# A change to a kernel

A Trainium2 kernel in raw Bass. Each change is traced through the code before it is run; then its result is given, and at the end why.

## The inputs

From the reference program:

~~~python
kernel_name = 'mk_seq_postln_d2_jaxref_r8_2b206b'
~~~

The reference program's inputs, by name, type and shape:

~~~text
L0_attn_x: float32 [32, 256, 128]
L0_attn_Q: float32 [16, 64, 128]
L0_attn_K: float32 [16, 64, 128]
L0_attn_VO: float32 [16, 128, 128]
L0_ffn_router_w: float32 [64, 128]
L0_ffn_w_gate: float32 [64, 128, 96]
L0_ffn_w_up: float32 [64, 128, 96]
L0_ffn_w_down: float32 [64, 96, 128]
L0_ffn_ws_gate_up: float32 [128, 192]
L0_ffn_ws_down: float32 [96, 128]
L1_attn_Wqkv: float32 [384, 128]
L1_attn_Wout: float32 [128, 128]
L1_attn_bout: float32 [128]
L1_ffn_w1_w: float32 [512, 128]
L1_ffn_w1_s: float32 [512]
L1_ffn_w2_w: float32 [512, 128]
L1_ffn_w2_s: float32 [512]
L1_ffn_h1_w: float32 [512, 512]
L1_ffn_h1_s: float32 [512]
L1_ffn_h2_w: float32 [512, 512]
L1_ffn_h2_s: float32 [512]
L1_ffn_w3_w: float32 [128, 512]
L1_ffn_w3_s: float32 [128]
~~~

## The kernel

This version passes the check below. Parts that the changes do not touch are left out, as marked.

~~~python
from contextlib import ExitStack
import numpy as np
import concourse.bass as bass
from concourse import mybir
F32 = mybir.dt.float32
F32R = mybir.dt.float32r
BF16 = mybir.dt.bfloat16
I32 = mybir.dt.int32
ALU = mybir.AluOpType
ACT = mybir.ActivationFunctionType
AX = mybir.AxisListType
P = 128
# ... lines 13 to 19 left out
PIECE = 512
class Signal:
    def __init__(self, nc, ctx, name, per=1, credit=0):
        self.sem = ctx.enter_context(nc.semaphore(name))
# ... lines 24 to 27 left out
def wait(engine, signal, b, k=1):
    v = signal.value(b, k)
    if isinstance(v, int) and v <= 0:
        return
    engine.wait_ge(signal.sem, v)
# ... lines 33 to 35 left out
class Order:
# ... lines 37 to 42 left out
    def link(self, instruction):
        self.n += 1
        instruction.then_inc(self.done.sem, 1)
        wait(self.engine, self.done, self.b, self.n)
    def end(self):
        assert self.n == self.done.per, (self.n, self.done.per)
def interleave(attention, mid, ffn, a, b, c, more):
    for pos in range(POSITIONS):
# ... lines 51 to 58 left out
        if a is None:
# ... lines 60 to 62 left out
def fill(attention, set_up=None):
    interleave(attention, set_up, None, 0, None if set_up is None else 0, None, True)
# ... lines 65 to 72 left out
def build(nc, A):
    NB, T, D = A["x"].shape
    H = A["vo"].shape[1] // D
    E = A["wgu"].shape[0] * 2
    KX = A["wd"].shape[2] // D
    FX = KX * P // 4
    R = A["q"].shape[0]
    DH = A["w1"].shape[1]
    KB = DH // P
    HP = H // 2
    TC = T // P
    assert (T, D, H, E, FX, TC, HP, KB) == (256, 128, 16, 64, 96, 2, 8, 4)
    GROUPS = E // 4
    PAIRS = E // 2
    with ExitStack() as ctx:
        def sb(name, shape, dt=F32):
            return ctx.enter_context(nc.sbuf_tensor(name, shape, dt))
        def bank(name):
            return ctx.enter_context(nc.psum_tensor(name, [P, 512], F32))
        def sig(name, per=1, credit=0):
            return Signal(nc, ctx, name, per, credit)
        xT_in = sb("xT_in", [P, T])
        x_res = sb("x_res", [P, TC, D])
        xh, xl = sb("xh", [P, T], F32R), sb("xl", [P, T], F32R)
        Ah, Al = sb("Ah", [P, H * D], F32R), sb("Al", [P, H * D], F32R)
# ... lines 98 to 101 left out
        negm = sb("negm", [P, 2, TC, 2], BF16)
        rden = sb("rden", [P, 2, TC])
        acc = sb("acc", [P, TC, D])
# ... lines 105 to 113 stand in the diff
        s1 = sb("s1", [P, KB])
        s2 = sb("s2", [P, KB])
        sh1 = sb("sh1", [P, KB])
# ... lines 117 to 123 stand in the diff
        ones_bf = sb("ones_bf", [P, P], BF16)
        before = sb("before", [P, P], BF16)
        headmask = sb("headmask", [P, P])
        ones = sb("ones", [P, P])
        minus_half = sb("minus_half", [P, TC])
        ln_eps = sb("ln_eps", [P, TC])
        spacer = sb("spacer", [P, 4])
        FF = sb("FF", [P, 3, KB * T])
# ... lines 132 to 138 stand in the diff
        veps = sb("veps", [P, 4, TC])
        rstd = sb("rstd", [P, 4, TC])
        x1, x2, x3 = sb("x1", [P, TC, D]), sb("x2", [P, TC, D]), sb("x3", [P, TC, D])
        x2b = sb("x2b", [P, TC, D])
        res, res_ffn = sb("res", [P, TC, D]), sb("res_ffn", [P, TC, D])
# ... lines 144 to 162 left out
        sth = sb("sth", [FX, T])
        st = sb("st", [FX, T])
        hs = sb("hs", [FX, T])
# ... lines 166 to 175 left out
        wgu_in = sb("wgu_in", [P, 4, 2 * 2 * FX])
        wd_in = sb("wd_in", [P, 2, KX * D])
        PAIR = TC * 2 * FX
        rth = a1[:, 0:PAIR].rearrange("p (c e n) -> p c e n", c=TC, e=2)
        rt = a1[:, PAIR:2 * PAIR].rearrange("p (c e n) -> p c e n", c=TC, e=2)
        rh = a3[:, 0:2 * PAIR].rearrange("p (c e n) -> p c e n", c=TC, e=4)
        rhT = kparts[:].rearrange("p a c d -> p (a c d)")
        wguh, wgul = (a[:, 0:2 * 4 * FX].rearrange("p (s n) -> p s n", s=2) for a in (a1h, a1l))
        coef8 = sb("coef8", [P, TC, 8])
        Y, G = bank("Y"), bank("G")
        S = [bank("S0"), bank("S1")]
# ... lines 187 to 192 stand in the diff
        g_ps, negm_sb = sig("g_ps", 2 * HP), sig("negm_sb", 2 * HP)
        s_ps, ex_sb = sig("s_ps", 2 * HP), sig("ex_sb", 2 * HP)
        v_ps, v_sb = sig("v_ps", 8), sig("v_sb", 8)
# ... lines 196 to 208 left out
        wo_read = sig("wo_read")
        x3_sb, x3T_ps, x3h_sb, x3l_sb = (sig(n) for n in ("x3_sb", "x3T_ps", "x3h_sb", "x3l_sb"))
# ... lines 211 to 216 stand in the diff
        rgu_ps, rth_sb, rt_sb = sig("rgu_ps", E), sig("rth_sb", E), sig("rt_sb", E, 2)
        rh_sb = sig("rh_sb", E, 4)
        rT_ps, rhT_sb = sig("rT_ps", TC * GROUPS, 2), sig("rhT_sb", TC * GROUPS, 2)
# ... lines 220 to 226 stand in the diff
        split_ld = [sig(f"split_ld{i}") for i in range(4)]
        vo_split = sig("vo_split")
        a_ps, ah_sb, al_sb = sig("a_ps"), sig("ah_sb"), sig("al_sb")
# ... lines 230 to 242 stand in the diff
        inexact_sum, low_flag = sb("inexact_sum", [P, 1]), sb("low_flag", [P, 1], I32)
        inexact_sb, low_ps, low_sb, inexact_sum_sb = (sig(n) for n in ("inexact_sb", "low_ps", "low_sb", "inexact_sum_sb"))
        block = ctx.enter_context(nc.Block())
        @block.sync
        def _(sp):
            sp.dma_start(q_in, A["q"]).then_inc(qk_ld.sem, 16)
            sp.dma_start(k_in, A["k"]).then_inc(qk_ld.sem, 16)
            sp.dma_start(xT_in[:], A["xT"][0]).then_inc(xT_ld.sem, 16)
            sp.dma_start(x_res[:], A["x"][0].rearrange("(c p) d -> p c d", p=P)).then_inc(x_ld.sem, 16)
            for i in range(4):
                sp.dma_start(stage_in[:, i, :], A["vo"][:, i * PIECE:(i + 1) * PIECE]).then_inc(vo_ld[i].sem, 16)
            for name, tile in SMALL:
                sp.dma_start(tile, A[name]).then_inc(small_ld.sem, 16)
            for name, tile in ROWS:
                sp.dma_start(tile[:], A[name].partition_broadcast(P)).then_inc(small_ld.sem, 16)
            for n, (name, c, w) in enumerate(PIECES):
                if n < 4:
                    sp.wait_ge(vo_split.sem, n + 1)
# ... lines 261 to 275 left out
            def rows(ap, b):
                if isinstance(b, int):
                    return ap[b]
                return ap[bass.ds(b, 1)].rearrange("a p d -> (a p) d")
            def step(a, b, c, more):
                if a is not None and more:
                    wait(sp, xl_sb, a)
                    sp.dma_start(xT_in[:], rows(A["xT"], a + 1)).then_inc(xT_ld.sem, 16)
                if b is not None:
                    experts_in(b)
                if a is not None and more:
                    wait(sp, comb, a, 1)
                    sp.dma_start(x_res[:], rows(A["x"], a + 1).rearrange("(c p) d -> p c d", p=P)).then_inc(x_ld.sem, 16)
                if c is not None:
# ... lines 290 to 299 left out
            wait(sp, out_st, NB - 1, 16)
        @block.gpsimd
        def _(pool):
# ... lines 303 to 323 left out
            for n, (name, c, w) in enumerate(PIECES):
                hi, lo = w_split[name]
                pool.wait_ge(split_hi.sem, n + 1)
                nc.gpsimd.tensor_tensor(lo[:, c:c + w], stage_in[:, n % 4, 0:w], hi[:, c:c + w].bitcast(F32),
                                        ALU.subtract).then_inc(split_lo.sem, 1)
            def inverse_std(b, n):
                wait(pool, var_sb[n], b)
                nc.gpsimd.tensor_tensor(veps[:, n, :], mv[:, n, :, 1], ln_eps[:], ALU.add).then_inc(veps_sb[n].sem, 1)
# ... lines 332 to 334 left out
            def low(out, full, hi, done):
                nc.gpsimd.tensor_tensor(out, full, hi.bitcast(F32), ALU.subtract).then_inc(done.sem, 1)
            def experts(b):
                on = pool.value_load(flag[0:1, 0:1], min_val=0, max_val=1)
                with pool.If(on > 0):
                    with pool.Fori(0, E // 8) as it:
                        for l in range(4):
                            wait(pool, rhi_sb, b, it * 4 + l + 1)
                            low(wgul[:, l % 2, :], wgu_in[:, l, :], wguh[:, l % 2, :], rlo_sb)
                with pool.Else():
                    pool.sem_inc(rlo_sb.sem, PAIRS)
            def mid(b, pos):
                if pos == 0:
                    inverse_std(b, 0)
                elif pos == 3:
                    wait(pool, ew_sb, b)
                    wait(pool, mask_sb, b)
                    nc.gpsimd.tensor_tensor(wm[:], ew[:], mask[:], ALU.mult).then_inc(wm_sb.sem, 1)
                elif pos == 2:
                    wait(pool, x1h_sb, b)
                    low(x1l[:], x1T[:], x1h[:], x1l_sb)
# ... lines 356 to 359 left out
                elif pos == 10:
                    wait(pool, x2h_sb, b)
                    low(x2l[:], x2T[:], x2h[:], x2l_sb)
                    for c in range(TC):
                        ins = nc.gpsimd.tensor_tensor(x2b[:, c, :], x2[:, c, :], bout[:], ALU.add)
                    ins.then_inc(x2b_sb.sem, 1)
                elif pos == 11:
                    wait(pool, kve_sb, b)
                    nc.gpsimd.tensor_tensor(kf, kmax, ke, ALU.add).then_inc(kf_sb.sem, 1)
                elif pos == 12:
                    wait(pool, qe_sb, b)
                    nc.gpsimd.tensor_tensor(qf[:], qmax[:], qe[:], ALU.add).then_inc(qf_sb.sem, 1)
                elif pos == 17:
                    inverse_std(b, 2)
            def ffn(c, pos):
                if pos == 1:
                    wait(pool, x3h_sb, c)
                    low(x3l[:], x3T[:], x3h[:], x3l_sb)
                elif 2 <= pos < 2 + KB:
                    t = slice((pos - 2) * T, (pos - 1) * T)
                    wait(pool, a1h_sb, c, pos - 1)
                    low(a1l[:, t], a1[:, t], a1h[:, t], a1l_sb)
                elif pos in (6, 7):
# ... lines 383 to 392 stand in the diff
            pool.sem_inc(rlo_sb.sem, rlo_sb.credit)
            pool.wait_ge(small_ld.sem, 16 * (len(SMALL) + len(ROWS)))
            fill(attention)
            pipeline(pool, attention, mid, ffn, NB)
        @block.tensor
        def _(pe):
            mm = nc.tensor.matmul
            def three(out, wh, wl, mh, ml):
                mm(out, wh, mh, start=True, stop=False)
                mm(out, wh, ml, start=False, stop=False)
                return mm(out, wl, mh, start=False, stop=True)
            pe.sem_inc(rT_ps.sem, rT_ps.credit)
# ... lines 405 to 419 stand in the diff
                ins.then_inc(y_ps.sem, 1)
            def guard(a, p, tc):
                wait(pe, yh_sb, a, p + 1)
                wait(pe, negm_sb, a, 2 * p + tc)
                for j in range(2):
                    c = j * T + tc * P
                    ins = mm(G[:, j * T:(j + 1) * T], yh[:, p % 2, c:c + P], xh[:], start=True, stop=True)
                ins.then_inc(g_ps.sem, 1)
            def scores(a, p, uc):
                wait(pe, yl_sb, a, p + 1)
                if p == 0:
# ... lines 431 to 438 stand in the diff
                mm(S[uc][:], xl[:, u], yh[:, p % 2, :], start=False, stop=False)
            def minus_max(a, p, uc):
                if uc == 0:
                    wait(pe, negm_sb, a, 2 * p + 2)
                for j in range(2):
                    for tc in range(TC):
                        c = j * T + tc * P
                        ins = mm(S[uc][:, c:c + P], negm[:, p % 2, tc, j:j + 1].to_broadcast([P, P]), ident_bf[:],
                                 start=False, stop=(j == 1 and tc == TC - 1))
                ins.then_inc(s_ps.sem, 1)
            def v_piece(a, n):
                uc, nb = n // 4, n % 4
                if n < 2:
                    wait(pe, ex_sb, a, 0)
                elif n < 4:
# ... lines 454 to 459 stand in the diff
            def weigh(a, p):
                wait(pe, ex_sb, a, 2 * p + 2)
                if p == 0:
                    wait(pe, v_sb, a, 8)
                for j in range(2):
# ... lines 465 to 467 left out
                    for tc in range(TC):
                        c = j * T + tc * P
                        for uc in range(TC):
                            ins = mm(O[j][:, tc * T:tc * T + D + 1], Ex[:, p % 2, uc, c:c + P], V[:, uc, h, :],
                                     start=(uc == 0), stop=(uc == TC - 1))
                    ins.then_inc(av_ps.sem, 1)
            def attention(part, a, p, more, between):
                if part == "start":
                    wait(pe, xl_sb, a)
# ... lines 477 to 508 left out
            def experts(b):
                on = pe.value_load(flag[0:1, 0:1], min_val=0, max_val=1)
                with pe.If(on > 0):
# ... lines 512 to 537 left out
                    def down(it, half):
                        g = it * 2 + half
                        for c in range(TC):
# ... lines 541 to 543 left out
                            for k in range(KX):
                                ins = mm(M[:, c * P:(c + 1) * P], rhT[:, (c * KX + k) * P:(c * KX + k + 1) * P],
                                         wd_in[:, half, k * D:(k + 1) * D], start=False, stop=False,
                                         skip_group_check=True)
# ... lines 548 to 569 left out
            def mid(b, pos):
                if pos == 0:
                    wait(pe, x1_sb, b)
                    wait(pe, wo_read, b, 0)
                    turn(M, x1).then_inc(x1T_ps.sem, 1)
# ... lines 575 to 579 left out
                elif pos == 3:
                    wait(pe, x1l_sb, b)
                    wait(pe, ew_sb, b)
                    wh, wl = w_split["wsgu"]
# ... lines 584 to 587 left out
                elif pos == 5:
# ... lines 589 to 594 left out
                    mm(M[:, 2 * E:3 * E], ones_bf[:], m1, start=False, stop=True).then_inc(cum_ps.sem, 1)
                elif pos == 6:
                    wait(pe, coef_sb, b)
                    for c in range(TC):
                        ins = mm(M[:, c * P:(c + 1) * P], hs[:, c * P:(c + 1) * P], wsd[:], start=(c == 0),
                                 stop=False, skip_group_check=True)
# ... lines 601 to 604 left out
                elif pos == 9:
                    wait(pe, x2_sb, b)
                    turn(M, x2).then_inc(x2T_ps.sem, 1)
                elif pos == 10:
                    wait(pe, x2l_sb, b)
                    wh, wl = w_split["wkv"]
                    for c in range(TC):
                        t = slice(c * P, (c + 1) * P)
                        ins = three(M[:, c * 2 * D:(c + 1) * 2 * D], x2h[:, t], x2l[:, t], wh[:], wl[:])
                    ins.then_inc(kv_ps.sem, 1)
                elif pos == 11:
                    wait(pe, kvm_sb, b)
                    wh, wl = w_split["wq"]
                    three(M[:, 0:T], wh[:], wl[:], x2h[:], x2l[:]).then_inc(q_ps.sem, 1)
                elif pos == 12:
                    wait(pe, kf_sb, b)
                    wait(pe, qm_sb, b)
                    for c in range(TC):
                        ins = mm(M[:, 0:D + 1], kf[:, c, :], vt[:, c, :], start=(c == 0), stop=(c == TC - 1))
                    ins.then_inc(kvp_ps.sem, 1)
                elif pos == 13:
                    wait(pe, kvz_sb, b)
                    wait(pe, qf_sb, b)
                    for c in range(TC):
                        ins = mm(M[:, c * 2 * D:c * 2 * D + D + G1], qf[:, c * P:(c + 1) * P], kvz[:], start=True,
                                 stop=True)
                    ins.then_inc(nd_ps.sem, 1)
                elif pos == 14:
                    wait(pe, o1_sb, b)
                    turn(M, o1).then_inc(oT_ps.sem, 1)
                elif pos == 15:
                    wait(pe, oT_sb, b)
                    for c in range(TC):
                        ins = mm(M[:, c * D:(c + 1) * D], oT[:, c * P:(c + 1) * P], wout[:], start=True, stop=True)
                    ins.then_inc(wo_ps.sem, 1)
            def ffn_products(c, pos, low):
                if pos == 0:
                    wait(pe, x3_sb, c)
                    wait(pe, w3_read, c, 0)
                    turn(F, x3).then_inc(x3T_ps.sem, 1)
                elif 1 <= pos < 1 + KB:
                    j = pos - 1
# ... lines 647 to 654 stand in the diff
                            ins = three(out, wh[:, w], wl[:, w], x3h[:], x3l[:])
                        else:
                            mm(out, wh[:, w], x3h[:], start=True, stop=False)
                            ins = mm(out, wh[:, w], x3l[:], start=False, stop=True)
                    ins.then_inc(w12_ps.sem, 1)
                elif pos in (5, 6, 8, 9):
                    n, name, mh, ml, lo, done = {
                        5: (0, "h1", a1h, a1l, a1l_sb, h1_ps), 6: (1, "h1", a1h, a1l, a1l_sb, h1_ps),
                        8: (0, "h2", a2h, a2l, a2l_sb, h2_ps), 9: (1, "h2", a2h, a2l, a2l_sb, h2_ps)}[pos]
                    if pos == 5:
                        wait(pe, a1_sb, c, KB)
                    elif pos == 6:
                        wait(pe, a2_sb, c, 1)
                    elif pos == 8:
                        wait(pe, a2_sb, c, 2)
# ... lines 670 to 696 stand in the diff
            pe.wait_ge(small_ld.sem, 16 * (len(SMALL) + len(ROWS)))
            pe.wait_ge(inexact_sb.sem, FFN_PIECES)
            for n in range(FFN_PIECES):
                ins = mm(M[:], ones_bf[:], inexact[:, n * PIECE:(n + 1) * PIECE], start=(n == 0),
# ... lines 701 to 704 left out
            with pe.If(low_on > 0):
                pipeline(pe, attention, mid, lambda c, pos: ffn_products(c, pos, True), NB)
            with pe.Else():
                pipeline(pe, attention, mid, lambda c, pos: ffn_products(c, pos, False), NB)
        @block.scalar
        def _(act):
            act_do = nc.scalar.activation
# ... lines 712 to 720 stand in the diff
                act_do(yh[:, p % 2, :], Y[:], ACT.Copy).then_inc(yh_sb.sem, 1)
            def v_copy(a, n):
# ... lines 723 to 725 left out
                uc, nb = n // 4, n % 4
                act_do(V[:, uc, 4 * nb:4 * nb + 4, 0:D], (S + O)[n % 4][:].rearrange("p (h d) -> p h d", d=D), ACT.Copy)\
                    .then_inc(v_sb.sem, 1)
            LATE = 4
            def exponentials(a, p):
                for uc in range(TC):
                    wait(act, s_ps, a, 2 * p + uc + 1)
                    wait(act, av_ps, a, 2 * p - 2)
                    act_do(Ex[:, p % 2, uc, :], S[uc][:], ACT.Exp, scale=SCALE).then_inc(ex_sb.sem, 1)
            def attention(part, a, p, more, between):
# ... lines 736 to 747 left out
                elif part == "values":
# ... lines 749 to 756 left out
                    if p == HP - 1 and more:
                        wait(act, xT_ld, a + 1, 16)
                        wait(act, s_ps, a, 2 * HP)
                        act_do(xh[:], xT_in[:], ACT.Copy).then_inc(xh_sb.sem, 1)
                else:
                    between()
            def experts(b):
                on = act.value_load(flag[0:1, 0:1], min_val=0, max_val=1)
                with act.If(on > 0):
                    def high(it, l):
                        wait(act, rw_ld[l], b, it * 16 + 16)
                        act_do(wguh[:, l % 2, :], wgu_in[:, l, :], ACT.Copy).then_inc(rhi_sb.sem, 1)
                    def tanh(it, l):
                        q = it * 4 + l
                        banks = (Y, O[1]) if l % 2 == 0 else S
                        for c in range(TC):
# ... lines 773 to 775 left out
                            act_do(rth[:, c, :, :], gate, ACT.Tanh, scale=0.5).then_inc(rth_sb.sem, 1)
# ... lines 777 to 815 left out
            def halves(full, hi, done):
                act_do(full, M[:, 0:T], ACT.Copy)
                act_do(hi, M[:, 0:T], ACT.Copy).then_inc(done.sem, 1)
            def mid(b, pos):
# ... lines 820 to 822 left out
                elif pos == 3:
                    wait(act, mask_sb, b)
                    for c in range(TC):
                        ins = act_do(ew[:, c, :], M[:, c * E:(c + 1) * E], ACT.Exp, bias=negmax[:, c:c + 1])
                    ins.then_inc(ew_sb.sem, 1)
                elif pos == 4:
                    wait(act, sgu_ps, b)
                    act_do(sth[:], M[0:FX, 0:T], ACT.Tanh, scale=0.5).then_inc(sth_sb.sem, 1)
# ... lines 831 to 836 left out
                elif pos == 11:
                    wait(act, kv_ps, b)
                    kv = M[:].rearrange("p (c n) -> p c n", c=TC)
                    act_do(kmin, kv[:, :, 0:D], ACT.Relu, scale=-1.0)
                    act_do(kmax, kv[:, :, 0:D], ACT.Relu)
                    act_do(vt[:, :, 0:D], kv[:, :, D:2 * D], ACT.Copy).then_inc(kvm_sb.sem, 1)
                    wait(act, kvm_sb, b)
                    act_do(ke, kmin, ACT.Exp, scale=-1.0).then_inc(kve_sb.sem, 1)
                elif pos == 12:
                    wait(act, q_ps, b)
                    act_do(qmin[:], M[:, 0:T], ACT.Relu, scale=-1.0)
                    act_do(qmax[:], M[:, 0:T], ACT.Relu).then_inc(qm_sb.sem, 1)
                    wait(act, qm_sb, b)
                    act_do(qe[:], qmin[:], ACT.Exp, scale=-1.0).then_inc(qe_sb.sem, 1)
                elif pos == 15:
                    wait(act, oT_ps, b)
                    act_do(oT[:], M[:, 0:T], ACT.Copy).then_inc(oT_sb.sem, 1)
            def a1_high(c, j):
                t = slice(j * T, (j + 1) * T)
                wait(act, a1_sb, c, j + 1)
                act_do(a1h[:, t], a1[:, t], ACT.Copy).then_inc(a1h_sb.sem, 1)
            def gelu(ps, out, scales, n, done):
                for j in range(2):
                    f = 2 * n + j
                    ins = act_do(out[:, f * T:(f + 1) * T], F[:, j * T:(j + 1) * T], ACT.Gelu, scale=scales[:, f:f + 1])
                ins.then_inc(done.sem, 1)
            def ffn(c, pos):
                if pos == 1:
                    wait(act, x3T_ps, c)
                    act_do(x3T[:], F[:, 0:T], ACT.Copy)
                    act_do(x3h[:], F[:, 0:T], ACT.Copy).then_inc(x3h_sb.sem, 1)
# ... lines 868 to 875 stand in the diff
                    a1_high(c, 3)
                if pos in (6, 7):
# ... lines 878 to 881 left out
                    act_do(a2h[:, 512 * n:512 * n + 512], a2[:, 512 * n:512 * n + 512], ACT.Copy).then_inc(a2h_sb.sem, 1)
                if pos in (9, 10):
# ... lines 884 to 889 stand in the diff
                    name, c, w = PIECES[n]
                    act.wait_ge(split_ld[n % 4].sem, 16 * (n // 4 + 1))
                    act_do(w_split[name][0][:, c:c + w], stage_in[:, n % 4, 0:w], ACT.Copy).then_inc(split_hi.sem, 1)
            fill(attention, high_halves)
            act.wait_ge(half_sb.sem, 4)
            pipeline(act, attention, mid, ffn, NB)
        @block.vector
        def _(dve):
            v = nc.vector
            links = Order(nc, ctx, dve, "mid_order", 9)
            ffn_links = Order(nc, ctx, dve, "ffn_order", KB)
            den_order = sig("den_order", H)
# ... lines 902 to 920 stand in the diff
            def y_low(a, p):
                wait(dve, yh_sb, a, p + 1)
                v.tensor_tensor(yl[:, p % 2, :], Y[:], yh[:, p % 2, :].bitcast(F32), ALU.subtract)\
# ... lines 924 to 929 left out
            def combine(a, h):
                wait(dve, av_ps, a, h + 1)
                o = O[h % 2][:].rearrange("p (c n) -> p c n", c=TC)
# ... lines 933 to 936 left out
                for tc in range(TC):
                    ins = v.scalar_tensor_tensor(out=acc[:, tc, :], in0=o[:, tc, 0:D], scalar=rden[:, h % 2, tc:tc + 1],
                                                 in1=(x_res if h == 0 else acc)[:, tc, :], op0=ALU.mult, op1=ALU.add)
# ... lines 940 to 949 left out
            def normalize(b, n, src, dst, done):
                wait(dve, rstd_sb[n], b)
                for c in range(TC):
                    ins = v.tensor_scalar(dst[:, c, :], src[:, c, :], mv[:, n, c, 0:1], rstd[:, n, c:c + 1],
                                          ALU.subtract, ALU.mult)
                ins.then_inc(done.sem, 1)
            def attention(part, a, p, more, between):
# ... lines 957 to 966 left out
                elif part == "values":
# ... lines 968 to 975 left out
                    if p == HP - 1 and more:
                        wait(dve, xh_sb, a + 1)
                        v.tensor_tensor(xl[:], xT_in[:], xh[:].bitcast(F32), ALU.subtract).then_inc(xl_sb.sem, 1)
# ... lines 979 to 1017 left out
            def mid(b, pos):
# ... lines 1019 to 1032 left out
                elif pos == 4:
                    wait(dve, wm_sb, b)
                    links.link(v.tensor_reduce(wsum[:], wm[:], AX.X, ALU.add))
                    links.link(v.reciprocal(wrec[:], wsum[:]))
                elif pos == 5:
# ... lines 1038 to 1040 left out
                    v.scalar_tensor_tensor(out=hs[:], in0=st[:], scalar=0.5, in1=M[0:FX, T:2 * T],
                                           op0=ALU.mult, op1=ALU.mult).then_inc(hs_sb.sem, 1)
                elif pos == 6:
# ... lines 1044 to 1049 left out
                    links.link(ins)
                    v.tensor_tensor(taken[:], tot, taken[:], ALU.add)
                    v.tensor_reduce(livemax[:], live[:], AX.X, ALU.max)
                    links.link(v.scalar_tensor_tensor(out=place[:], in0=place[:], scalar=CAPACITY, in1=wm[:],
                                                      op0=ALU.is_lt, op1=ALU.mult))
                    wait(dve, rw_ld[3], b, 0)
                    v.tensor_scalar(flag[:], livemax[:], 1.0, None, ALU.min)
                    for c in range(TC):
                        ins = v.tensor_scalar(coef[:, c, :], place[:, c, :], wrec[:, c:c + 1], 0.5, ALU.mult, ALU.mult)
                    ins.then_inc(coef_sb.sem, 1)
                elif pos == 8:
# ... lines 1061 to 1064 left out
                    v.tensor_tensor(res[:], M[:, 0:T].rearrange("p (c d) -> p c d", c=TC), x1[:], ALU.add)\
# ... lines 1066 to 1070 left out
                elif pos == 13:
                    wait(dve, kvp_ps, b)
                    v.tensor_tensor(kvz[:, 0:D], M[:, 0:D], headmask[:], ALU.mult)
                    one_each = headmask[:].rearrange("p (g e) -> p g e", e=HEAD_DIM1)[:, :, 0]
                    v.tensor_scalar(kvz[:, D:D + G1], one_each, M[:, D:D + 1], None, ALU.mult)\
                        .then_inc(kvz_sb.sem, 1)
                elif pos == 14:
                    wait(dve, nd_ps, b)
                    nd = M[:].rearrange("p (c n) -> p c n", c=TC)
                    links.link(v.tensor_scalar(den[:], nd[:, :, D:D + G1], Z_EPS, None, ALU.add))
                    links.link(v.reciprocal(dinv[:], den[:]))
                    for c in range(TC):
                        ins = v.tensor_tensor(o1[:, c, :].rearrange("p (g e) -> p g e", e=HEAD_DIM1),
                                              nd[:, c, 0:D].rearrange("p (g e) -> p g e", e=HEAD_DIM1),
                                              dinv[:, c, :].to_broadcast([P, G1, HEAD_DIM1]), ALU.mult)
                    ins.then_inc(o1_sb.sem, 1)
                elif pos == 16:
                    wait(dve, wo_ps, b)
                    wait(dve, x2b_sb, b)
                    v.tensor_tensor(res[:], M[:, 0:T].rearrange("p (c d) -> p c d", c=TC), x2b[:], ALU.add)\
                        .then_inc(wo_read.sem, 1)
                elif pos == 17:
                    wait(dve, wo_read, b)
                    spread(b, 2, res)
                    links.end()
# ... lines 1096 to 1120 stand in the diff
            def scales_ready():
                dve.wait_ge(const_sb.sem, 5)
                dve.wait_ge(small_ld.sem, 16 * (len(SMALL) + len(ROWS)))
                v.tensor_scalar(s1half[:], s1[:], 0.5, None, ALU.mult).then_inc(half_sb.sem, 1)
                v.tensor_tensor(s12half[:], s1[:], s2[:], ALU.mult).then_inc(half_sb.sem, 1)
                dve.wait_ge(half_sb.sem, 3)
                v.tensor_scalar(s12half[:], s12half[:], 0.5, None, ALU.mult).then_inc(half_sb.sem, 1)
                dve.wait_ge(half_sb.sem, 4)
            def inexact_weights(_, pos):
                n = pos - 3
                if FIRST_FFN <= n < len(PIECES):
                    name, c, w = PIECES[n]
                    m = (n - FIRST_FFN) * PIECE
                    dve.wait_ge(split_lo.sem, n + 1)
                    v.tensor_scalar(inexact[:, m:m + w], w_split[name][1][:, c:c + w].bitcast(F32), 0.0, None,
                                    ALU.not_equal).then_inc(inexact_sb.sem, 1)
            def low_halves():
                dve.wait_ge(low_ps.sem, 1)
                v.tensor_reduce(inexact_sum[:], M[:], AX.X, ALU.add).then_inc(inexact_sum_sb.sem, 1)
# ... lines 1140 to 1144 left out
            pipeline(dve, attention, mid, ffn, NB)
def kernel(**inputs):
# ... lines 1147 to 1150 left out
    nb, t, d = x.shape
    heads, rank, _ = g["L0_attn_Q"].shape
    experts, _, fx = g["L0_ffn_w_gate"].shape
    kb = g["L1_ffn_h1_w"].shape[0] // 128
    def blocks(w):
        wt = w.T
        return wt.reshape(-1, 128, wt.shape[1]).transpose(1, 0, 2)
    def by_feature(s):
        return s.reshape(-1, 128).T
    wqkv = g["L1_attn_Wqkv"]
    gate_up = np.concatenate([g["L0_ffn_w_gate"], g["L0_ffn_w_up"]], axis=2)
    arrays = {
        "x": x,
        "xT": x.transpose(0, 2, 1),
        "q": g["L0_attn_Q"].transpose(1, 0, 2).reshape(rank, heads * d),
        "k": g["L0_attn_K"].transpose(1, 0, 2).reshape(rank, heads * d),
        "vo": g["L0_attn_VO"].transpose(1, 0, 2).reshape(d, heads * d),
        "rw": g["L0_ffn_router_w"].T,
        "wgu": gate_up.reshape(experts // 2, 2, d, 2 * fx).transpose(0, 2, 1, 3).reshape(experts // 2, d, 4 * fx),
        "wd": g["L0_ffn_w_down"].reshape(experts // 4, fx * 4 // 128, 128, d).transpose(0, 2, 1, 3)
        .reshape(experts // 4, 128, -1),
        "wsgu": g["L0_ffn_ws_gate_up"],
        "wsd": g["L0_ffn_ws_down"],
        "wq": wqkv[0:d].T,
        "wkv": wqkv[d:3 * d].T,
        "wout": g["L1_attn_Wout"].T,
        "bout": g["L1_attn_bout"],
        "w1": g["L1_ffn_w1_w"].T,
# ... lines 1179 to 1190 stand in the diff
    aps = {k: nc.dram_tensor("in_" + k, a.shape, mybir.dt.from_np(a.dtype), kind="ExternalInput").ap()
           for k, a in arrays.items()}
# ... lines 1193 to 1196 left out
~~~

## The check

Each version is built for the chip and then run in the instruction-level simulator with its race detector on. The run must end, and the outputs must be finite and agree with the reference within bounds. A version can fail by a data race, a semaphore race, a deadlock, NaN or inf, wrong values, a read of memory that it has not written, or a refusal by the build. The simulator fills memory that was never written with NaN and refuses most reads of bytes that still belong to an earlier tile. The race detector takes semaphore waits and drains, with what follows from them, as order. Queue order serves between TensorE's matmuls and transposes, except in the row-tile case below; on another engine it does not order a compute instruction's write after an earlier compute instruction's read, whatever the distance. It also counts as data races, when nothing orders them, two engines on one PSUM bank and 32-partition quadrant, reads included; two matmuls from different row tiles of one tiling mode into one bank and quadrant; and two Pool instructions in which different Q7 cores both read or both write the same 16 partitions, the cores being counted from each operand's start partition. A wait on an engine's compute instruction covers its earlier compute instructions. Most reads of SBUF or PSUM bytes last written under another tensor's name are refused, padding included.

## Change 1, to the kernel above

~~~diff
--- before.py
+++ after.py
@@ -105,9 +105,8 @@
         stage_in = sb("stage_in", [P, 4, PIECE])
         w_split = {}
         for name, cols in (("w1", DH), ("w2", DH), ("h1", KB * DH), ("h2", KB * DH),
-                           ("wsgu", 2 * FX), ("wq", D), ("wkv", 2 * D)):
+                           ("w3", KB * D), ("wsgu", 2 * FX), ("wq", D), ("wkv", 2 * D)):
             w_split[name] = (sb(name + "h", [P, cols], F32R), sb(name + "l", [P, cols], F32R))
-        w3 = sb("w3", [P, KB, D])
         wsd = sb("wsd", [FX, D])
         wout = sb("wout", [P, D])
         rw = sb("rw", [P, E])
@@ -117,7 +116,7 @@
         sh2 = sb("sh2", [P, KB])
         s1half = sb("s1half", [P, KB])
         s12half = sb("s12half", [P, KB])
-        s3 = sb("s3", [P, D])
+        s3 = sb("s3", [P, 1])
         bout = sb("bout", [P, D])
         ident = sb("ident", [P, P])
         ident_bf = sb("ident_bf", [P, P], BF16)
@@ -132,7 +131,9 @@
         a1, a2, a3 = FF[:, 0, :], FF[:, 1, :], FF[:, 2, :]
         a1h, a1l = sb("a1h", [P, KB * T], F32R)[:], sb("a1l", [P, KB * T], F32R)[:]
         a2h, a2l = sb("a2h", [P, KB * T], F32R)[:], sb("a2l", [P, KB * T], F32R)[:]
-        fth = sb("fth", [P, T])
+        a3h, a3l = a2h, a2l
+        fT = sb("fT", [P, T])
+        fth = sb("fth", [P, 2, T])
         ft = sb("ft", [P, T])
         stats = sb("stats", [P, 4, TC, 6])
         mv = sb("mv", [P, 4, TC, 2])
@@ -187,6 +188,12 @@
         O = [bank("O0"), bank("O1")]
         M = bank("M")
         F = bank("F")
+        def w12_bank(c, j):
+            return S[0] if alone(c) and j % 2 else F
+        def alone(c):
+            return isinstance(c, int) and c >= NB - 2
+        def before_w12(c, j):
+            return j - 1 if alone(c) else j
         x_ld, xT_ld = sig("x_ld", 16), sig("xT_ld", 16)
         xh_sb, xl_sb = sig("xh_sb"), sig("xl_sb")
         y_ps, yh_sb, yl_sb = sig("y_ps", HP), sig("yh_sb", HP), sig("yl_sb", HP)
@@ -211,6 +218,8 @@
         w12_ps, fth_sb, a1_sb, a1h_sb, a1l_sb = (sig(n, KB) for n in ("w12_ps", "fth_sb", "a1_sb", "a1h_sb", "a1l_sb"))
         h1_ps, a2_sb, a2h_sb, a2l_sb = (sig(n, 2) for n in ("h1_ps", "a2_sb", "a2h_sb", "a2l_sb"))
         h2_ps, a3_sb = sig("h2_ps", 2), sig("a3_sb", 2)
+        a3h_sb, a3l_sb = sig("a3h_sb", 2), sig("a3l_sb", 2)
+        fT_sb, f_ps = sig("fT_sb"), sig("f_ps")
         w3_ps, w3_read, yout_sb, out_st = sig("w3_ps"), sig("w3_read"), sig("yout_sb"), sig("out_st", 16)
         rw_ld = [sig(f"rw_ld{i}", 4 * PAIRS) for i in range(4)]
         rwd_ld = [sig(f"rwd_ld{i}", 8 * GROUPS) for i in range(2)]
@@ -220,7 +229,7 @@
         rd_ps = sig("rd_ps", GROUPS, 4)
         rhi_sb, rlo_sb = sig("rhi_sb", PAIRS), sig("rlo_sb", PAIRS, 4)
         c8_sb = sig("c8_sb", 8)
-        wm_sb, res_ffn_sb = sig("wm_sb"), sig("res_ffn_sb")
+        wm_sb = sig("wm_sb")
         const_sb, half_sb, ones_sb = sig("const_sb"), sig("half_sb"), sig("ones_sb")
         small_ld, qk_ld = sig("small_ld"), sig("qk_ld")
         vo_ld = [sig(f"vo_ld{i}") for i in range(4)]
@@ -230,13 +239,12 @@
         split_hi, split_lo = sig("split_hi"), sig("split_lo")
         q_in = Ex[0:R, :, :, :].rearrange("p a b c -> p (a b c)")
         k_in = FF[0:R, 0:2, :].rearrange("p a b -> p (a b)")
-        SMALL = [("w3", w3[:]), ("wsd", wsd[:]), ("wout", wout[:]), ("rw", rw[:]), ("s1", s1[:]), ("s2", s2[:]),
+        SMALL = [("s3", s3[:]), ("wsd", wsd[:]), ("wout", wout[:]), ("rw", rw[:]), ("s1", s1[:]), ("s2", s2[:]),
                  ("sh1", sh1[:]), ("sh2", sh2[:])]
-        ROWS = [("s3", s3), ("bout", bout)]
+        ROWS = [("bout", bout)]
         PIECES = [(name, c, min(PIECE, w_split[name][0].shape[1] - c))
-                  for name in ("wsgu", "wkv", "wq", "w1", "w2", "h1", "h2")
+                  for name in ("wsgu", "wkv", "wq", "w1", "w2", "h1", "h2", "w3")
                   for c in range(0, w_split[name][0].shape[1], PIECE)]
-        FFN_WEIGHTS = ("w1", "w2", "h1", "h2")
         FIRST_FFN = [name for name, _, _ in PIECES].index("w1")
         FFN_PIECES = len(PIECES) - FIRST_FFN
         inexact = FF[:].rearrange("p a b -> p (a b)")[:, 0:FFN_PIECES * PIECE // 2].bitcast(BF16)
@@ -383,10 +391,12 @@
                     t = slice((pos - 6) * 512, (pos - 5) * 512)
                     wait(pool, a2h_sb, c, pos - 5)
                     low(a2l[:, t], a2[:, t], a2h[:, t], a2l_sb)
-                elif pos == 13:
-                    wait(pool, w3_read, c)
-                    nc.gpsimd.tensor_tensor(res_ffn[:], res_ffn[:], x3[:], ALU.add).then_inc(res_ffn_sb.sem, 1)
-                elif pos == 14:
+                elif pos == 12:
+                    for n in range(2):
+                        t = slice(n * 512, (n + 1) * 512)
+                        wait(pool, a3h_sb, c, n + 1)
+                        low(a3l[:, t], a3[:, t], a3h[:, t], a3l_sb)
+                elif pos == 15:
                     inverse_std(c, 3)
             def attention(part, a, p, more, between):
                 between()
@@ -405,15 +415,15 @@
             pe.sem_inc(rd_ps.sem, rd_ps.credit)
             pe.wait_ge(qk_ld.sem, 32)
             for n in range(4):
-                if n >= 2:
-                    pe.wait_ge(al_sb.sem, n - 1)
                 for j in range(4):
                     h = 4 * n + j
-                    ins = mm(S[n % 2][:, j * D:(j + 1) * D], q_in[:, h * D:(h + 1) * D], k_in[:, h * D:(h + 1) * D],
+                    ins = mm((M, F, O[0], O[1])[n][:, j * D:(j + 1) * D], q_in[:, h * D:(h + 1) * D], k_in[:, h * D:(h + 1) * D],
                              start=True, stop=True)
                 ins.then_inc(a_ps.sem, 1)
             def y(a, p):
                 wait(pe, yl_sb, a, p)
+                if isinstance(a, int) and a == 0 and p % 2 == 0:
+                    pe.wait_ge(al_sb.sem, p // 2 + 1)
                 for j in range(2):
                     w = slice((2 * p + j) * D, (2 * p + j + 1) * D)
                     ins = three(Y[:, j * T:(j + 1) * T], Ah[:, w], Al[:, w], xh[:], xl[:])
@@ -431,8 +441,6 @@
                     wait(pe, v_sb, a, 5 + uc)
                 else:
                     wait(pe, ex_sb, a, 2 * p + uc - 1)
-                if p == 0 and uc == 0 and isinstance(a, int) and a == 0:
-                    pe.wait_ge(al_sb.sem, 4)
                 u = slice(uc * P, (uc + 1) * P)
                 mm(S[uc][:], xh[:, u], yh[:, p % 2, :], start=True, stop=False)
                 mm(S[uc][:], xh[:, u], yl[:, p % 2, :], start=False, stop=False)
@@ -454,6 +462,10 @@
                     wait(pe, comb, a, 0)
                 else:
                     wait(pe, v_sb, a, n - 3)
+                if isinstance(a, int) and a == 0 and uc == 0:
+                    pe.wait_ge(vo_split.sem, nb + 1)
+                    if n >= 2:
+                        pe.wait_ge(al_sb.sem, n + 1)
                 u = slice(uc * P, (uc + 1) * P)
                 w = slice(nb * 512, (nb + 1) * 512)
                 three((S + O)[n % 4][:], xh[:, u], xl[:, u], VOh[:, w], VOl[:, w]).then_inc(v_ps.sem, 1)
@@ -647,8 +659,9 @@
                     if j == 0:
                         wait(pe, x3l_sb, c)
                     else:
-                        wait(pe, a1_sb, c, j)
-                    for out, name in ((F[:, 0:T], "w1"), (F[:, T:2 * T], "w2")):
+                        wait(pe, a1_sb, c, before_w12(c, j))
+                    B = w12_bank(c, j)
+                    for out, name in ((B[:, 0:T], "w1"), (B[:, T:2 * T], "w2")):
                         wh, wl = w_split[name]
                         w = slice(j * P, (j + 1) * P)
                         if low:
@@ -670,27 +683,36 @@
                     elif pos == 9:
                         wait(pe, a3_sb, c, 1)
                     wh, wl = w_split[name]
-                    for j in range(2):
-                        for kb in range(KB):
+                    for kb in range(KB):
+                        if n == 0:
+                            wait(pe, lo, c, kb + 1 if lo is a1l_sb else kb // 2 + 1)
+                        for j in range(2):
                             w = slice(kb * DH + (2 * n + j) * P, kb * DH + (2 * n + j + 1) * P)
                             t = slice(kb * T, (kb + 1) * T)
                             o = F[:, j * T:(j + 1) * T]
-                            if j == 0 and n == 0:
-                                wait(pe, lo, c, kb + 1 if lo is a1l_sb else kb // 2 + 1)
-                            mm(o, wh[:, w], mh[:, t], start=(kb == 0), stop=False)
+                            first, last = kb == 0 and j == 0, kb == KB - 1 and j == 1
+                            mm(o, wh[:, w], mh[:, t], start=first, stop=False, skip_group_check=True)
                             if low:
-                                mm(o, wl[:, w], mh[:, t], start=False, stop=False)
-                            ins = mm(o, wh[:, w], ml[:, t], start=False, stop=(kb == KB - 1))
+                                mm(o, wl[:, w], mh[:, t], start=False, stop=False, skip_group_check=True)
+                            ins = mm(o, wh[:, w], ml[:, t], start=False, stop=last, skip_group_check=True)
                     ins.then_inc(done.sem, 1)
-                elif pos == 12:
+                elif pos == 13:
                     wait(pe, a3_sb, c, 2)
+                    wh, wl = w_split["w3"]
+                    for kb in range(KB):
+                        w, t = slice(kb * D, (kb + 1) * D), slice(kb * T, (kb + 1) * T)
+                        if kb % 2 == 0:
+                            wait(pe, a3l_sb, c, kb // 2 + 1)
+                        mm(F[:, 0:T], wh[:, w], a3h[:, t], start=(kb == 0), stop=False)
+                        if low:
+                            mm(F[:, 0:T], wl[:, w], a3h[:, t], start=False, stop=False)
+                        ins = mm(F[:, 0:T], wh[:, w], a3l[:, t], start=False, stop=(kb == KB - 1))
+                    ins.then_inc(w3_ps.sem, 1)
+                elif pos == 14:
+                    wait(pe, fT_sb, c)
                     for t in range(TC):
-                        for kb in range(KB):
-                            ins = mm(F[:, t * D:(t + 1) * D], a3[:, kb * T + t * P:kb * T + (t + 1) * P], w3[:, kb, :],
-                                     start=(kb == 0), stop=(kb == KB - 1))
-                    ins.then_inc(w3_ps.sem, 1)
-            pe.wait_ge(al_sb.sem, 4)
-            pe.wait_ge(vo_split.sem, 4)
+                        ins = nc.tensor.transpose(F[:, T + t * P:T + (t + 1) * P], fT[:, t * P:(t + 1) * P], ident[:])
+                    ins.then_inc(f_ps.sem, 1)
             pe.wait_ge(const_sb.sem, 5)
             pe.wait_ge(ones_sb.sem, 6)
             fill(attention)
@@ -712,9 +734,10 @@
             act.sem_inc(rhT_sb.sem, rhT_sb.credit)
             for n in range(4):
                 act.wait_ge(a_ps.sem, n + 1)
-                act_do(Ah[:, n * 512:(n + 1) * 512], S[n % 2][:], ACT.Copy).then_inc(ah_sb.sem, 1)
-            act.wait_ge(xT_ld.sem, 16)
-            act_do(xh[:], xT_in[:], ACT.Copy).then_inc(xh_sb.sem, 1)
+                act_do(Ah[:, n * 512:(n + 1) * 512], (M, F, O[0], O[1])[n][:], ACT.Copy).then_inc(ah_sb.sem, 1)
+                if n == 0:
+                    act.wait_ge(xT_ld.sem, 16)
+                    act_do(xh[:], xT_in[:], ACT.Copy).then_inc(xh_sb.sem, 1)
             def y_high(a, p):
                 wait(act, y_ps, a, p + 1)
                 wait(act, s_ps, a, 2 * p - 2)
@@ -868,8 +891,9 @@
                 if 2 <= pos < 2 + KB:
                     j = pos - 2
                     wait(act, w12_ps, c, j + 1)
-                    wait(act, a1_sb, c, j)
-                    act_do(fth[:], F[:, 0:T], ACT.Tanh, scale=s1half[:, j:j + 1]).then_inc(fth_sb.sem, 1)
+                    wait(act, a1_sb, c, before_w12(c, j))
+                    act_do(fth[:, j % 2, :], w12_bank(c, j)[:, 0:T], ACT.Tanh, scale=s1half[:, j:j + 1])\
+                        .then_inc(fth_sb.sem, 1)
                 if pos in (3, 4, 5):
                     a1_high(c, pos - 3)
                 if pos == 5:
@@ -884,6 +908,14 @@
                     n = pos - 9
                     wait(act, h2_ps, c, n + 1)
                     gelu(h2_ps, a3, sh2, n, a3_sb)
+                if pos == 11:
+                    for n in range(2):
+                        wait(act, a3_sb, c, n + 1)
+                        t = slice(512 * n, 512 * n + 512)
+                        act_do(a3h[:, t], a3[:, t], ACT.Copy).then_inc(a3h_sb.sem, 1)
+                if pos == 14:
+                    wait(act, w3_ps, c)
+                    act_do(fT[:], F[:, 0:T], ACT.Copy, scale=s3[:, 0:1]).then_inc(fT_sb.sem, 1)
             def high_halves(_, pos):
                 if 1 <= pos <= len(PIECES):
                     n = pos - 1
@@ -902,19 +934,17 @@
             vo_hi = sig("vo_hi")
             for n in range(4):
                 w = slice(n * PIECE, (n + 1) * PIECE)
+                dve.wait_ge(ah_sb.sem, n + 1)
+                v.tensor_tensor(Al[:, w], (M, F, O[0], O[1])[n][:], Ah[:, w].bitcast(F32), ALU.subtract)\
+                    .then_inc(al_sb.sem, 1)
+                if n == 0:
+                    dve.wait_ge(xh_sb.sem, 1)
+                    v.tensor_tensor(xl[:], xT_in[:], xh[:].bitcast(F32), ALU.subtract).then_inc(xl_sb.sem, 1)
                 dve.wait_ge(vo_ld[n].sem, 16)
                 v.tensor_copy(VOh[:, w], stage_in[:, n, :]).then_inc(vo_hi.sem, 1)
-            for n in range(4):
-                w = slice(n * PIECE, (n + 1) * PIECE)
                 dve.wait_ge(vo_hi.sem, n + 1)
                 v.tensor_tensor(VOl[:, w], stage_in[:, n, :], VOh[:, w].bitcast(F32), ALU.subtract)\
                     .then_inc(vo_split.sem, 1)
-            for n in range(4):
-                w = slice(n * 512, (n + 1) * 512)
-                dve.wait_ge(ah_sb.sem, n + 1)
-                v.tensor_tensor(Al[:, w], S[n % 2][:], Ah[:, w].bitcast(F32), ALU.subtract).then_inc(al_sb.sem, 1)
-            dve.wait_ge(xh_sb.sem, 1)
-            v.tensor_tensor(xl[:], xT_in[:], xh[:].bitcast(F32), ALU.subtract).then_inc(xl_sb.sem, 1)
             v.memset(taken[:], 0.0).then_inc(half_sb.sem, 1)
             dve.sem_inc(rt_sb.sem, rt_sb.credit)
             dve.sem_inc(rh_sb.sem, rh_sb.credit)
@@ -1096,25 +1126,24 @@
             def ffn(c, pos):
                 if pos == 0:
                     ffn_links.start(c)
-                    wait(dve, res_ffn_sb, c, 0)
                     normalize(c, 2, res, x3, x3_sb)
                 elif 2 <= pos < 2 + KB:
                     j = pos - 2
+                    B = w12_bank(c, j)
                     wait(dve, fth_sb, c, j + 1)
-                    ffn_links.link(v.scalar_tensor_tensor(out=ft[:], in0=fth[:], scalar=1.0, in1=F[:, 0:T],
+                    wait(dve, a1_sb, c, j)
+                    ffn_links.link(v.scalar_tensor_tensor(out=ft[:], in0=fth[:, j % 2, :], scalar=1.0, in1=B[:, 0:T],
                                                           op0=ALU.add, op1=ALU.mult))
-                    v.scalar_tensor_tensor(out=a1[:, j * T:(j + 1) * T], in0=F[:, T:2 * T],
+                    v.scalar_tensor_tensor(out=a1[:, j * T:(j + 1) * T], in0=B[:, T:2 * T],
                                            scalar=s12half[:, j:j + 1], in1=ft[:], op0=ALU.mult, op1=ALU.mult)\
                         .then_inc(a1_sb.sem, 1)
-                elif pos == 13:
-                    wait(dve, w3_ps, c)
-                    for t in range(TC):
-                        ins = v.tensor_tensor(res_ffn[:, t, :], F[:, t * D:(t + 1) * D], s3[:], ALU.mult)
-                    ins.then_inc(w3_read.sem, 1)
-                elif pos == 14:
-                    wait(dve, res_ffn_sb, c)
+                elif pos == 15:
+                    wait(dve, f_ps, c)
+                    v.tensor_tensor(res_ffn[:], F[:, T:2 * T].rearrange("p (c d) -> p c d", c=TC), x3[:], ALU.add)\
+                        .then_inc(w3_read.sem, 1)
+                    wait(dve, w3_read, c)
                     spread(c, 3, res_ffn)
-                elif pos == 15:
+                elif pos == 16:
                     wait(dve, out_st, c, 0)
                     normalize(c, 3, res_ffn, yout, yout_sb)
                     ffn_links.end()
@@ -1179,12 +1208,12 @@
         "w2": g["L1_ffn_w2_w"].T,
         "h1": blocks(g["L1_ffn_h1_w"]).reshape(128, -1),
         "h2": blocks(g["L1_ffn_h2_w"]).reshape(128, -1),
-        "w3": blocks(g["L1_ffn_w3_w"]),
+        "w3": blocks(g["L1_ffn_w3_w"]).reshape(128, -1),
         "s1": by_feature(g["L1_ffn_w1_s"]),
         "s2": by_feature(g["L1_ffn_w2_s"]),
         "sh1": by_feature(g["L1_ffn_h1_s"]),
         "sh2": by_feature(g["L1_ffn_h2_s"]),
-        "s3": g["L1_ffn_w3_s"],
+        "s3": by_feature(g["L1_ffn_w3_s"]),
     }
     nc = bacc.Bacc("TRN2", target_bir_lowering=False, num_devices=1)
     arrays = {k: np.ascontiguousarray(v) for k, v in arrays.items()}
~~~

### Trace

1. Hunks in order.
- w3 joins `w_split` as F32R high/low pairs [P,512]. `s3` shrinks to [P,1].
- `a3h, a3l = a2h, a2l`; new `fT` [P,256]; `fth` gets two slots.
- `w12_bank`, `alone` and `before_w12` are new: for c >= NB-2, odd j uses S[0].
- New signals are a3h_sb, a3l_sb, fT_sb and f_ps. res_ffn_sb is removed.
- SMALL, ROWS and PIECES change.
- Pool: low halves of a3 at pos 12, inverse_std at 15.
- PE preamble: A products go to M, F, O0, O1. al_sb and vo_split waits move into `y` and `v_piece`.
- PE FFN: w12 banks; h1/h2 loop order; w3 at pos 13, transposes at 14.
- ACT: xh after the first Ah; tanh slots; a3h at 11; fT at 14.
- DVE: preamble order; ffn positions 15 and 16.
- Host: w3 and s3 layouts.

2. Set-up products. n=0..3 write M, F, O0, O1, 512 columns each, with no PE wait between them. ACT waits `a_ps.sem, n + 1` and reads the bank; DVE waits `ah_sb.sem, n + 1` before reading it. ACT may be on bank n+1 while DVE is on bank n, and these are different banks. Neither waits on anything later from PE, so no cycle arises.

3. Is Al ready for `y`? Pair p uses columns 256p to 256p+255. p=0,1 lie in piece 0 (wait 1), p=2,3 in piece 1 (wait 2), p=6,7 in piece 3 (wait 4). `p // 2 + 1` on even p matches, and `fill` passes a=0 as an int. al_sb implies ah_sb. "start" waits xl_sb.

4. Can a V product overwrite an A bank still being read? n=2 writes O[0], which holds A piece 2, and waits al_sb 3. n=3 writes O[1] and waits al_sb 4. n=0,1 use S, which A no longer touches. VO columns of nb are covered by vo_split nb+1; n=4..7 follow on the same queue. M is next used by the inexact sum, and F by the first ffn, both after al_sb 4 on PE. The removed waits all have a successor.

5. DVE preamble. VOl piece n waits vo_hi n+1, incremented by the preceding copy. SP's waits on vo_split n+1 before reusing stage slot n still match. ACT makes xh after Ah piece 0, DVE waits xh_sb 1, and no later ACT wait precedes it.

6. PIECES. wsgu, wkv and wq give 3; w1, w2 1 each; h1, h2 4 each; w3 1: 14 pieces, 11 for the FFN. `inexact` takes 11*256 = 2816 of FF's 3072 fp32 columns. k_in's reads are finished, because DVE passed ah_sb. high_halves ends at pos 14 and inexact_weights at pos 16; mid already uses pos 17. PE waits inexact_sb 11, which implies split_lo 14, so w3 high and low are written before use.

7. SMALL is still 8 entries and ROWS 1; all waits use `len`. s3 arrives as [128,1]. w3 becomes [128, KB*D], block kb at kb*128: `wh[:, w]` gives [k, D], and the output F[:,0:T] is [D, T]. The scale per output feature is then per partition, as `scale=s3[:, 0:1]` needs.

8. w12 for c >= NB-2. PE: j=0 F; j=1 S0, wait a1_sb 0; j=2 F, wait 1; j=3 S0, wait 2. Item j-2 is finished by DVE, and by ACT, since DVE waits fth_sb first. ACT writes fth slot j%2 after a1_sb j-1, so its last reader j-2 is done. At j=0 the value is 4c-1, covering the previous item 2, slot 0's last user. For c=0 it is negative and returns. DVE's `wait(dve, a1_sb, c, j)` orders ft's rewrite after the previous read.

9. Is S[0] free then? The three arguments lag by one each as far as printed: x1 of b follows attention, and x3 of c follows mid pos 17. So c=NB-2 goes with a None and b=NB-1; the pipeline's body is left out. PE mid pos 0 waits x1_sb of NB-1, which follows the last combine, av_ps and ex_sb. Experts use S, but their inner lines are partly left out. PE at pos 5 waits a1_sb 4, so any later expert product comes after the S[0] readers. For c=NB-1 the preceding mid on PE waited x2_sb, which follows the expert sums and therefore the gate readers.

10. h1/h2 interleave j in one bank. Only kb=0, j=0 has start. The Trainium skill's PSUM page says that it clears the bank's bits on the quadrants written, and that a later matmul without it overwrites where bits are clear. Columns 256..511 are first written by j=1 with start False, hence overwrite; kb=1..3 add. Both halves complete before `done`. Sums are right. The wait on `lo` at each kb for n=0 is retained.

11. a3h over a2h. ACT pos 11 follows its wait on h2_ps 2, which covers all PE reads of a2h and a2l. Pool's earlier reads of a2h precede a2l_sb, on which PE waited. Pool's a3l waits a3h_sb n+1. PE waits a3l_sb 1 at kb=0 and 2 at kb=2. The next a2h write on ACT follows `wait(act, w3_ps, c)` at pos 14, which covers PE and Pool reads. a3's next writers, gelu or the expert `rh`, are behind the w3_ps or f_ps chain as well.

12. Bank F in the tail. PE pos 13 waits a3_sb 2, after gelu's reads. ACT reads columns 0..255, then PE transposes into 256..511 after fT_sb. DVE reads after f_ps and increments w3_read; PE's next turn waits w3_read. fT's rewrite waits the next w3_ps, a later PE instruction than the transposes reading it. ACT, DVE and PE are never on F together.

13. x3 is read by DVE at pos 15 and rewritten at pos 0 of the next c; `wait(dve, w3_read, c)` completes that read first, so removing res_ffn_sb leaves no gap. res_ffn's rewrite at pos 15 follows normalize's reads through the intervening ffn link waits. Pool pos 15 needs var_sb[3] from DVE pos 15, and DVE pos 16 needs rstd: no cycle.

14. Legality and space. The DVE add has one PSUM input; Pool touches SBUF only; fT and ident are both F32. All eight banks exist already. Growth is 4096-2048 for w3, -508 for s3, +1024 for fT, +1024 for fth: 3588 bytes per partition. Several allocations are left out, so the total cannot be formed; the known ones are large, and a margin cannot be shown.

15. No printed line leads to a failure. The riskiest new access is the PE write of S[0] in the last two FFNs, closed by mid's x1_sb wait before it and a1_sb waits after it. Remaining risks are the unseen space total and the unseen pipeline lines. The forecast is a pass.

Verdict before the run: it passes the check (chance of passing: 79 in 100).

### Result

The version passed the check.

## Why change 1 passed

A near version failed with a data race:

~~~text
RaceCondition: Single-core race (core 0)
WRITE(ft) without proper synchronization with prior op READ(ft) which is DVE instruction #5148, but this WRITE is only synchronized with DVE instructions through #5147.
Prior Instruction I-14487 : DVE TensorScalarPtr wait:S[ffn_order]>=121 out=[dt.float32@FF_set:[[3072, 128], [1, 256]]] in=[dt.float32@F_set+256:[[512, 128], [1, 256]], dt.float32@s12half_set:[[4, 128], [1, 1]], dt.float32@ft_set:[[256, 128], [1, 256]]] op0=AluOpType.mult reverse0=False op1=AluOpType.mult reverse1=False apply_transpose=False is_tensor_scalar_addr=False is_scalar_tensor_tensor=True is_tensor_tensor_scan=False negate_second_output=False  update:S[a1_sb]++1
[cut]
~~~

From that version to this one:

~~~diff
--- before.py
+++ after.py
@@ -1132,4 +1132,5 @@
                     B = w12_bank(c, j)
                     wait(dve, fth_sb, c, j + 1)
+                    wait(dve, a1_sb, c, j)
                     ffn_links.link(v.scalar_tensor_tensor(out=ft[:], in0=fth[:, j % 2, :], scalar=1.0, in1=B[:, 0:T],
                                                           op0=ALU.add, op1=ALU.mult))
~~~

The `ft` buffer is one [P, T] tile, written by the first `scalar_tensor_tensor` of each w12 item and read by the second. `before_w12` lets PE and ACT run one item ahead for `alone(c)`: ACT's tanh of item j waits only for `a1_sb` at j - 1. So `wait(dve, fth_sb, c, j + 1)` no longer implies that DVE finished item j - 1. `wait(dve, a1_sb, c, j)` restores that order: `a1_sb` is incremented by the instruction that reads `ft`.

The near version lacks exactly that line. Its message names a DVE write of `ft` ordered only through #5147, while the read is #5148. The reader waits for `ffn_order` at 121, which is 4 * 30 + 1, so it is item j = 0 of c = 30. Its operands agree: `FF_set` from column 0, `F_set+256` and the first column of `s12half_set`. The racing write is likely that of j = 1. For c not alone, the ACT wait on `a1_sb` at j still gave the order.

The deciding rule comes from the check: queue order on an engine other than TensorE does not order a compute instruction's write after an earlier compute instruction's read. The message applies it.

On a chip. No chip run of this version is shown, and a pass in the simulator leaves that open.

The trace in hindsight. The forecast was right. Step 8 decided it: "DVE's `wait(dve, a1_sb, c, j)` orders ft's rewrite after the previous read" is the line that the near version lacks. One remark in step 8 is false: "For c=0 it is negative and returns". The message's 121 puts an item at c = 30, so NB is at least 31, c = 0 is not `alone`, and `before_w12(0, 0)` is 0. The wait returns there as well. Step 9 rested on left-out pipeline and expert lines, and step 14 could not form the space total. The pass settles the build's space check, and that the detector found no conflict on S[0].

To carry over. When a change lets the producing engines run one item further ahead, check each single-buffered scratch tile of the consumer, here `ft`, for a wait that orders its rewrite after the previous item's read, even when both are on one VectorE queue.
